# A change to a kernel

A Trainium2 kernel in Tile. Each change is traced through the code before it is run; then its result is given, and at the end why.

## The kernel

This version passes the check below. Parts that the changes do not touch are left out, as marked.

~~~python
from contextlib import ExitStack
import concourse.bass as bass
import concourse.tile as tile
from concourse import mybir
from concourse.masks import make_identity
from concourse._compat import with_exitstack
F32 = mybir.dt.float32
F16 = mybir.dt.float16
F32R = mybir.dt.float32r
BF16 = mybir.dt.bfloat16
I32 = mybir.dt.int32
AF = mybir.ActivationFunctionType
OP = mybir.AluOpType
AX = mybir.AxisListType
SLOPE = 0.2
EPS = 1e-5
ROUND = 1.5 * 2 ** 23
TINY = 1.1754943508222875e-38
def weave(main, n, side, m):
    done = 0
    for i, _ in enumerate(main):
        while done < m * (i + 1) // n:
            next(side, None)
            done += 1
    for _ in side:
        pass
def rows_of(ap, parts, n, offset=0):
    return bass.AP(tensor=ap.tensor, offset=ap.offset + offset, ap=[[0, parts], [1, n]])
@with_exitstack
def tile_sorted_graph(
    ctx: ExitStack,
    tc: tile.TileContext,
# ... lines 33 to 46 left out
):
    nc = tc.nc
    N, D = x.shape
    E = src.shape[0]
    NE = gate_W.shape[1]
    T = 125
    NT = N // T
    KF = D // 128
# ... lines 55 to 58 left out
    NB = (E + 127) // 128
    NC = (NB + 127) // 128
    ND, BITS = 5, 3
    SC = N // ND
    SB = SC // T
    assert SC == SB * T
    def edge(t, side):
        q = t / NT
        return E * q + side * 5.0 * (E * q * (1 - q)) ** 0.5
    window = [(max(0, int(edge(t, -1) // 128)), min(NB - 1, int((edge(t + 1, 1) - 1) // 128)))
              for t in range(NT)]
    assert (E // 32) << (BITS * (ND - 1)) < 1 << 24 or \
        max(hi - lo + 1 for lo, hi in window) * 128 << (BITS * (ND - 1)) <= 1 << 24
    const = ctx.enter_context(tc.tile_pool(name="const", bufs=1))
    adj = ctx.enter_context(tc.tile_pool(name="adj", bufs=1))
    node = ctx.enter_context(tc.tile_pool(name="node", bufs=NT))
    small = ctx.enter_context(tc.tile_pool(name="small", bufs=4))
    psum = ctx.enter_context(tc.tile_pool(name="psum", bufs=8, space=bass.MemoryType.PSUM))
    def bank(name):
        return psum.tile([128, 512], F32, name=name, tag="bank")
    def node_tile(name, pool, dtype=F32):
        return pool.tile([T, D], dtype, name=name, tag="node")
    def split(v, name, pool, relu=False):
        hi = node_tile(name + "_hi", pool, F32R)
        nc.scalar.activation(hi, v, AF.Relu if relu else AF.Copy)
        lo = node_tile(name + "_lo", pool, F32R)
        if relu:
            nc.vector.scalar_tensor_tensor(lo, v, 0.0, hi.bitcast(F32), op0=OP.max, op1=OP.subtract)
        else:
            nc.vector.tensor_sub(lo, v, hi.bitcast(F32))
        return hi, lo
    def load_w(w, name, pool):
        t = pool.tile([128, KF, D], F32, name=name, tag="w")
        nc.sync.dma_start(t, w.rearrange("(k p) n -> p k n", p=128))
        return t
    ident = const.tile([128, 128], F32, name="ident")
    make_identity(nc, ident)
    ones = const.tile([128, 128], F32, name="ones")
    nc.vector.memset(ones, 1.0)
    eps = const.tile([128, 1], F32, name="eps")
    nc.vector.memset(eps, EPS)
    blT = const.tile([128, 2 * NE * KF], F32, name="blT")
    gw_sb = const.tile([128, KF, NE], F32, name="gw_sb")
    gb = const.tile([T, NE], F32, name="gb")
    inv_col = const.tile([T, NT], F32, name="inv_col")
    deg = const.tile([T, NT], F32, name="deg")
    sums = const.tile([T, ND * len(chunks)], F32, name="sums")
    AT = adj.tile([T, NT, N], F32R, name="AT")
    AT32 = AT.bitcast(F32)
    def norms(tiles):
        n = len(tiles)
        mv = small.tile([T, NT, 2], F32, name="mv")
        for i, xt in enumerate(tiles):
            st = small.tile([T, 6], F32, name="st")
            nc.vector.bn_stats(st, xt)
            nc.vector.bn_aggr(mv[:, i, :], st)
        rs = small.tile([T, NT], F32, name="rs")
        nc.scalar.activation(rs[:, :n], mv[:, :n, 1], AF.Sqrt, bias=eps[:T, :])
        nc.vector.reciprocal(rs[:, :n], rs[:, :n])
        return [(mv[:, i, 0:1], rs[:, i:i + 1]) for i in range(n)]
    def normalize(o, xt, norm):
        nc.vector.tensor_scalar(o, xt, norm[0], norm[1], op0=OP.subtract, op1=OP.mult)
    def transposed(o, hT):
        p = bank("p_t")
        pv = p.rearrange("p (k n) -> p k n", k=KF)
        for k in range(KF):
            nc.tensor.transpose(pv[:, k, :T], o[:, k * 128:(k + 1) * 128], ident[:T, :T])
        nc.scalar.activation(hT, pv[:, :, :T], AF.Relu)
    def as_rows(p, columns):
        for i, s in enumerate(columns):
            nc.tensor.transpose(p[:, i * T:(i + 1) * T], s.to_broadcast([T, 128]), ident[:T, :T])
    att = tc.alloc_tile_pool(name="att", bufs=NT, side="right")
    sdb = att.tile([T, N], F32, name="sdb", bufs=1)
    gat = tc.alloc_tile_pool(name="gat", bufs=3, side="right")
    build = tc.alloc_tile_pool(name="build", bufs=1, side="right")
    hot = tc.alloc_tile_pool(name="hot", bufs=2, side="right")
    prep = tc.alloc_tile_pool(name="prep", bufs=1)
    raws = {}
    for name, ap in (("dst", dst), ("src", src)):
        raw = prep.tile([128, NC, 128], I32, name=f"raw_{name}")
# ... lines 139 to 149 left out
    NI = N + 128 - T
    iota = build.tile([128, NI], F16, name="iota")
    nc.gpsimd.iota(iota, pattern=[[1, NI]], base=0, channel_multiplier=0,
                   allow_small_or_imprecise_dtypes=True)
    SW = SC + 2
    RING = max(hi - lo + 1 for lo, hi in window) + 4
    ring = build.tile([128, RING, SW], BF16, name="ring")
    nc.gpsimd.memset(ring, 1.0)
    xs = []
    for t in range(NT):
        xt = node_tile(f"x{t}", node)
        nc.sync.dma_start(xt, x[t * T:(t + 1) * T, :])
        xs.append(xt)
    HD = D // 2
    W_sb = build.tile([128, KF, 2, HD + 1], F32, name="W_sb")
    for k in range(KF):
        nc.sync.dma_start(W_sb[:, k, :, :HD],
                          W[k * 128:(k + 1) * 128, :].rearrange("p (h n) -> p h n", h=2))
    a_b = prep.tile([128, 2, 2, HD], F32, name="a_b")
    nc.sync.dma_start(a_b.rearrange("p a h n -> p (a h n)"), rows_of(a, 128, 2 * D))
    bw_b = build.tile([128, 2, HD + 1], F32, name="bw_b")
    for h in range(2):
        nc.sync.dma_start(bw_b[:, h, :HD], rows_of(b_w, 128, HD, offset=h * HD))
    ba_b = prep.tile([128, 1], F32, name="ba_b")
    nc.sync.dma_start(ba_b, rows_of(b_a, 128, 1))
    nc.sync.dma_start(gw_sb, gate_W.rearrange("(k p) e -> p k e", p=128))
    nc.sync.dma_start(gb, rows_of(gate_b, T, NE))
    bl_sb = prep.tile([2 * NE * KF, 128], F32, name="bl_sb")
    nc.sync.dma_start(bl_sb, bl.rearrange("e l (m p) -> (e l m) p", p=128))
    idx = {}
    for name in ("dst", "src"):
        f = prep.tile([128, NC, 128], F32, name=f"f_{name}")
# ... lines 182 to 185 left out
        i = build.tile([128, NC * 128], F32, name=f"i_{name}")
        nc.vector.tensor_copy(i, p[:, :NC * 128])
        idx[name] = i
    low = build.tile([128, NC * 128], F32, name="low")
    val = build.tile([128, NC * 128], I32, name="val")
    q = prep.tile([128, NC * 128], F32, name="q")
    shift = 0.5 - 0.5 / SC
    nc.vector.tensor_scalar(q, idx["src"], 1.0 / SC, -shift, op0=OP.mult, op1=OP.add)
    nc.vector.tensor_scalar(q, q, ROUND, -ROUND, op0=OP.add, op1=OP.add)
    nc.vector.scalar_tensor_tensor(low, q, float(-SC), idx["src"], op0=OP.mult, op1=OP.add)
    nc.vector.tensor_scalar(val, q, float(BITS), 127.0, op0=OP.mult, op1=OP.add)
    nc.vector.tensor_scalar(val, val, 23, None, op0=OP.logical_shift_left)
    val = val.bitcast(F32)
    for half in range(2):
        junk = prep.tile([128, 2, HD], F32, name="junk", bufs=2)
        for k in range(KF):
            nc.vector.scalar_tensor_tensor(junk, W_sb[:, k, :, :HD], 1.0, a_b[:, half, :, :],
                                           op0=OP.mult, op1=OP.mult,
                                           accum_out=W_sb[:, k, half, HD:])
        nc.vector.scalar_tensor_tensor(junk, bw_b[:, :, :HD], 1.0, a_b[:, half, :, :],
                                       op0=OP.mult, op1=OP.mult, accum_out=bw_b[:, half, HD:])
    nc.vector.tensor_add(bw_b[:, 1, HD:], bw_b[:, 1, HD:], ba_b)
    p = bank("p_bl")
    nc.tensor.transpose(p[:, :2 * NE * KF], bl_sb, ident[:2 * NE * KF, :2 * NE * KF])
    nc.vector.tensor_copy(blT, p[:, :2 * NE * KF])
    hW = []
    xnorms = []
    def project(t):
        if t % 5 == 0:
            xnorms.extend(norms(xs[t:t + 5]))
        xn = hot.tile([T, D], F32, name="xn")
        normalize(xn, xs[t], xnorms[t])
        hT = hot.tile([128, KF, T], F32, name="hT")
        transposed(xn, hT)
        yield
        h = att.tile([T, 2, HD + 1], F32, name=f"hW{t}", tag="hW")
        for half in range(2):
            p = bank("p_h")
            for k in range(KF):
                nc.tensor.matmul(p[:T, :HD + 1], hT[:, k, :], W_sb[:, k, half, :],
                                 start=(k == 0), stop=(k == KF - 1))
            nc.vector.tensor_add(h[:, half, :], p[:T, :HD + 1], bw_b[:T, half, :])
        hW.append(h)
        yield
    def score_rows(ci):
        (t0, t1), c = chunks[ci], cols[ci]
        p = bank("p_row")
        as_rows(p, [hW[t][:, 0, HD:] for t in range(t0, t1)])
        nc.scalar.copy(sdb[:, c], p[:T, :(t1 - t0) * T])
    made = set()
    def count(ci):
        (t0, t1), c = chunks[ci], cols[ci]
        n = c.stop - c.start
        packT = hot.tile([T, SB, 512], I32, name="packT")
        for t in range(t0, t1):
            lo, hi = window[t]
            nb = hi - lo + 1
            hd = hot.tile([128, RING - 4, 128], BF16, name="hd")
            nc.vector.tensor_tensor(
                hd[:, :nb, :], iota[:, None, t * T:t * T + 128].to_broadcast([128, nb, 128]),
                idx["dst"][:, lo:hi + 1, None].to_broadcast([128, nb, 128]), op=OP.is_equal)
            yield
            p = bank("p_a")
            for j in range(lo, hi + 1):
                hs = ring[:, j % RING, :]
                if j not in made:
                    nc.vector.tensor_scalar(hs[:, :SC], iota[:, :SC], low[:, j:j + 1],
                                            val[:, j:j + 1], op0=OP.is_equal, op1=OP.mult)
                    made.add(j)
                nc.tensor.matmul(p[:, :SW], hd[:, j - lo, :], hs, start=(j == lo), stop=(j == hi))
                if (j - lo) % 4 == 3 and j < hi:
                    yield
            pack = hot.tile([T, SC], F32, name="pack")
            nc.scalar.copy(pack, p[:T, :SC])
            nc.scalar.copy(deg[:, t:t + 1], p[:T, SC:SC + 1])
            yield
            p = bank("p_x")
            for b in range(SB):
                nc.tensor.transpose(p[:T, b * T:(b + 1) * T], pack[:, b * T:(b + 1) * T],
                                    ident[:T, :T])
            nc.scalar.copy(packT[:, :, (t - t0) * T:(t - t0 + 1) * T],
                           p[:T, :SC].rearrange("p (b n) -> p b n", b=SB))
        for d in range(ND):
            dig = hot.tile([T, SB, 512], I32, name="dig")
            if d < ND - 1:
                nc.vector.tensor_scalar(dig[:, :, :n], packT[:, :, :n], BITS * d, (1 << BITS) - 1,
                                        op0=OP.logical_shift_right, op1=OP.bitwise_and)
            else:
                nc.vector.tensor_scalar(dig[:, :, :n], packT[:, :, :n], BITS * d, None,
                                        op0=OP.logical_shift_right)
            k = ci * ND + d
            nc.scalar.activation(AT[:, d * SB:(d + 1) * SB, c], dig[:, :, :n], AF.Copy,
                                 accum_out=sums[:, k:k + 1])
            yield
    def attend(ci):
        (t0, t1), c = chunks[ci], cols[ci]
        n = c.stop - c.start
        po = [bank("p_o") for _ in range(t0, t1)]
        den = gat.tile([T, 512], F32, name="den", bufs=2)
        ls = {}
        for s in range(NT + 1):
            if s < NT:
                z = gat.tile([T, 512], F32, name="z")
                nc.scalar.activation(z[:, :n], sdb[:, c], AF.Identity, bias=hW[s][:, 1, HD:])
                l = ls[s] = gat.tile([T, 512], F32, name="l")
                nc.vector.scalar_tensor_tensor(l[:, :n], z[:, :n], SLOPE, z[:, :n],
                                               op0=OP.mult, op1=OP.max)
                nc.scalar.activation(l[:, :n], l[:, :n], AF.Exp)
                yield
            if s > 0:
                P = gat.tile([T, 512], F32, name="P")
                nc.vector.tensor_mul(P[:, :n], ls.pop(s - 1)[:, :n], AT32[:, s - 1, c])
                if s == 1:
                    nc.gpsimd.tensor_copy(den[:, :n], P[:, :n])
                else:
                    nc.gpsimd.tensor_add(den[:, :n], den[:, :n], P[:, :n])
                for i in range(t1 - t0):
                    nc.tensor.matmul(po[i][:T, :], P[:, i * T:(i + 1) * T], hW[s - 1][:, :, :HD],
                                     start=(s == 1), stop=(s == NT))
                yield
        p = bank("p_den")
        for i in range(t1 - t0):
            nc.tensor.matmul(p[:T, i:i + 1], den[:, i * T:(i + 1) * T], ones[:T, :1],
                             start=True, stop=True)
        rden = small.tile([T, 4], F32, name="rden")
        nc.vector.tensor_scalar(rden[:, :t1 - t0], p[:T, :t1 - t0], TINY, None, op0=OP.max)
# ... lines 312 to 315 left out
        yield
    def second_norm(ci):
        (t0, t1), c = chunks[ci], cols[ci]
        p = bank("p_deg")
# ... lines 320 to 323 left out
        for t, norm in zip(range(t0, t1), found):
# ... lines 325 to 329 left out
            yield
    def gate(t):
        for k in range(KF):
            nc.tensor.matmul(pg[:, t, :], h2T[:, k, t * T:(t + 1) * T], gw_sb[:, k, :],
                             start=(k == 0), stop=(k == KF - 1))
        yield
    def in_turn(*tasks):
        for t in tasks:
            yield from t
    prep.release()
    def steps(ci):
        blocks = [window[t][1] - window[t][0] + 1 for t in range(*chunks[ci])]
        return sum(2 + (nb - 1) // 4 for nb in blocks) + ND
# ... lines 343 to 347 left out
    nc.vector.tensor_scalar(inv_col, deg, 1.0, None, op0=OP.max)
    nc.vector.reciprocal(inv_col, inv_col)
    nc.vector.tensor_reduce(sums[:, :1], sums, axis=AX.X, op=OP.add)
    p = bank("p_sum")
    nc.tensor.matmul(p[:T, :1], ones[:T, :T], sums[:, :1], start=True, stop=True)
    nc.vector.tensor_copy(total, p[:1, :1])
    hot.release()
    build.release()
    feat = ctx.enter_context(tc.tile_pool(name="feat", bufs=1))
    h2T = feat.tile([128, KF, N], F32, name="h2T", tag="feat")
    h2 = [None] * NT
    halves = tc.alloc_tile_pool(name="halves", bufs=2 * NT)
    inv = halves.tile([128, N], F32, name="inv", bufs=1)
# ... lines 361 to 363 left out
    early = range(chunks[2][0])
    weave(second_norm(2), 1 + 2 * (NT - len(early)), in_turn(*(gate(t) for t in early)), len(early))
    for t in range(len(early), NT):
        for _ in gate(t):
            pass
    gat.release()
    att.release()
    g = const.tile([T, NT, NE], F32, name="g")
    nc.vector.tensor_tensor(g, pg, gb[:, None, :].to_broadcast([T, NT, NE]), op=OP.add)
    gm = const.tile([T, NT], F32, name="gm")
    nc.vector.tensor_reduce(gm, g, axis=AX.X, op=OP.max)
    nc.vector.tensor_tensor(g, g, gm[:, :, None].to_broadcast([T, NT, NE]), op=OP.subtract)
    nc.scalar.activation(g, g, AF.Exp)
    nc.vector.tensor_reduce(gm, g, axis=AX.X, op=OP.add)
    nc.vector.reciprocal(gm, gm)
    nc.vector.tensor_tensor(g, g, gm[:, :, None].to_broadcast([T, NT, NE]), op=OP.mult)
    rank = const.tile([T, NE, NT], F32, name="rank")
    for e in range(NE):
        nc.vector.memset(rank[:, e, :], float(NE - 1 - e))
    for e in range(NE):
        for f in range(e + 1, NE):
            ge = small.tile([T, NT], F32, name="ge")
            nc.vector.tensor_tensor(ge, g[:, :, e], g[:, :, f], op=OP.is_ge)
            nc.vector.tensor_sub(rank[:, e, :], rank[:, e, :], ge)
            nc.vector.tensor_add(rank[:, f, :], rank[:, f, :], ge)
    gw = const.tile([T, NE, NT], F32, name="gw")
    for e in range(NE):
        nc.vector.scalar_tensor_tensor(gw[:, e, :], rank[:, e, :], 2.0, g[:, :, e],
                                       op0=OP.is_lt, op1=OP.mult)
    late = ctx.enter_context(tc.tile_pool(name="late", bufs=KF, side="right"))
    wts = ctx.enter_context(tc.tile_pool(name="wts", bufs=3, side="right"))
    agT = [late.tile([128, N], F32, name="agT") for _ in range(KF)]
    thirds = [slice(0, 418), slice(418, 834), slice(834, N)]
    for c in thirds:
        n = c.stop - c.start
        for m in range(KF):
            p = bank("p_ag")
            for s in range(NT):
                for i in range(2):
                    nc.tensor.matmul(p[:, :n], h2[s][i][:, m * 128:(m + 1) * 128], AT[:, s, c],
                                     start=(s == 0 and i == 0), stop=(s == NT - 1 and i == 1))
            nc.vector.tensor_mul(agT[m][:, c], p[:, :n], inv[:, c])
    halves.release()
    halves = ctx.enter_context(tc.tile_pool(name="halves2", bufs=2 * NT))
    late_node = ctx.enter_context(tc.tile_pool(name="late_node", bufs=5))
    for e in range(NE):
        wl0, wr0 = load_w(Wl[e, 0], "wl0", wts), load_w(Wr[e, 0], "wr0", wts)
        h1T = [late.tile([128, N], F32, name="h1T") for _ in range(KF)]
        for c in thirds:
            n = c.stop - c.start
            for m in range(KF):
                ms = slice(m * 128, (m + 1) * 128)
                p = bank("p_1")
                for k in range(KF):
                    nc.tensor.matmul(p[:, :n], wr0[:, k, ms], h2T[:, k, c], start=(k == 0),
                                     stop=False)
                for k in range(KF):
                    nc.tensor.matmul(p[:, :n], wl0[:, k, ms], agT[k][:, c], start=False,
                                     stop=(k == KF - 1))
                col = (2 * e) * KF + m
                nc.scalar.activation(h1T[m][:, c], p[:, :n], AF.Relu, bias=blT[:, col:col + 1])
        wl1, wr1 = load_w(Wl[e, 1], "wl1", wts), load_w(Wr[e, 1], "wr1", wts)
        b1 = node_tile("b1", late_node)
        nc.sync.dma_start(b1, rows_of(bl[e, 1], T, D))
        us = []
        for s in range(NT):
            p = bank("p_u")
            for k in range(KF):
                nc.tensor.matmul(p[:T, :], h1T[k][:, s * T:(s + 1) * T], wl1[:, k, :],
                                 start=(k == 0), stop=(k == KF - 1))
            us.append(split(p[:T, :], "u", halves))
        for t in range(NT):
            ts = slice(t * T, (t + 1) * T)
            p = bank("p_r")
            for k in range(KF):
                nc.tensor.matmul(p[:T, :], h1T[k][:, ts], wr1[:, k, :], start=(k == 0),
                                 stop=(k == KF - 1))
            own = node_tile("own", late_node)
            nc.vector.tensor_add(own, p[:T, :], b1)
            p = bank("p_2")
            for s in range(NT):
                for i in range(2):
                    nc.tensor.matmul(p[:T, :], AT[:, s, ts], us[s][i],
                                     start=(s == 0 and i == 0), stop=(s == NT - 1 and i == 1))
            y = node_tile("y", late_node)
            nc.vector.scalar_tensor_tensor(y, p[:T, :], inv_col[:, t:t + 1], own,
                                           op0=OP.mult, op1=OP.add)
            nc.scalar.activation(y, y, AF.Relu, scale=gw[:, e, t:t + 1])
            nc.gpsimd.tensor_add(xs[t], xs[t], y)
            if e == NE - 1:
                nc.sync.dma_start(out[t * T:(t + 1) * T, :], xs[t])
@with_exitstack
def tile_any_graph(
    ctx: ExitStack,
    tc: tile.TileContext,
    x: bass.AP,
# ... lines 460 to 471 left out
):
    nc = tc.nc
    N, D = x.shape
    E = src.shape[0]
    NE = gate_W.shape[1]
    T = 125
    NT = N // T
    KF = D // 128
# ... lines 480 to 483 left out
    JE = E // 128
    tail = E - JE * 128
    NJ = JE + (tail > 0)
    const = ctx.enter_context(tc.tile_pool(name="const", bufs=1))
    adj = ctx.enter_context(tc.tile_pool(name="adj", bufs=1))
    node = ctx.enter_context(tc.tile_pool(name="node", bufs=3 * NT))
    feat = ctx.enter_context(tc.tile_pool(name="feat", bufs=KF))
    wts = ctx.enter_context(tc.tile_pool(name="wts", bufs=3))
    small = ctx.enter_context(tc.tile_pool(name="small", bufs=4))
    psum = ctx.enter_context(tc.tile_pool(name="psum", bufs=8, space=bass.MemoryType.PSUM))
    def bank(name):
        return psum.tile([128, 512], F32, name=name, tag="bank")
    def node_tile(name):
        return node.tile([T, D], F32, name=name, tag="node")
    def load_w(w, name):
        t = wts.tile([128, KF, D], F32, name=name, tag="w")
        nc.sync.dma_start(t, w.rearrange("(k p) n -> p k n", p=128))
        return t
    ident = const.tile([128, 128], F32, name="ident")
    make_identity(nc, ident)
    ones = const.tile([128, 128], F32, name="ones")
    nc.vector.memset(ones, 1.0)
    blT = const.tile([128, 2 * NE * KF], F32, name="blT")
    gw_sb = const.tile([128, KF, NE], F32, name="gw_sb")
    gb = const.tile([T, NE], F32, name="gb")
    s_dst = const.tile([T, NT], F32, name="s_dst")
    s_src = const.tile([T, NT], F32, name="s_src")
    sdb = const.tile([T, N], F32, name="sdb")
    AT = [adj.tile([T, N], F32, name=f"AT{s}") for s in range(NT)]
    degp = const.tile([T, N], F32, name="degp")
    def layernorm(xt, o):
        st = small.tile([T, 6], F32, name="st")
        nc.vector.bn_stats(st, xt)
        mv = small.tile([T, 2], F32, name="mv")
        nc.vector.bn_aggr(mv, st)
        sd = small.tile([T, 1], F32, name="sd")
        nc.vector.tensor_scalar(sd, mv[:, 1:2], EPS, None, op0=OP.add)
        nc.scalar.activation(sd, sd, AF.Sqrt)
        rs = small.tile([T, 1], F32, name="rs")
        nc.vector.reciprocal(rs, sd)
        nc.vector.tensor_scalar(o, xt, mv[:, 0:1], rs, op0=OP.subtract, op1=OP.mult)
    def transposed(o, t, hT):
        p = bank("p_t")
        pv = p.rearrange("p (k n) -> p k n", k=KF)
        for k in range(KF):
            nc.tensor.transpose(pv[:, k, :T], o[:, k * 128:(k + 1) * 128], ident[:T, :T])
        for k in range(KF):
            nc.scalar.activation(hT[k][:, t * T:(t + 1) * T], pv[:, k, :T], AF.Relu)
    with tc.tile_pool(name="build", bufs=1) as build, tc.tile_pool(name="hot", bufs=4) as hot:
        idx = {}
        for name, ap in (("dst", dst), ("src", src)):
            raw = build.tile([128, JE], I32, name=f"raw_{name}")
            nc.sync.dma_start(raw, ap[:JE * 128].rearrange("(p j) -> p j", p=128))
            f = build.tile([128, NJ], F32, name=f"f_{name}")
            if tail:
                rt = build.tile([tail, 1], I32, name=f"tail_{name}")
# ... lines 540 to 544 left out
        NI = N + 6
        iota = build.tile([128, NI], F16, name="iota")
        nc.gpsimd.iota(iota, pattern=[[1, NI]], base=0, channel_multiplier=0,
                       allow_small_or_imprecise_dtypes=True)
        xs = []
# ... lines 550 to 554 left out
        bw_b = build.tile([T, D], F32, name="bw_b")
        nc.sync.dma_start(bw_b, rows_of(b_w, T, D))
        a_b = build.tile([T, 2 * D], F32, name="a_b")
        nc.sync.dma_start(a_b, rows_of(a, T, 2 * D))
        ba_b = build.tile([T, 1], F32, name="ba_b")
# ... lines 560 to 562 left out
        bl_sb = build.tile([2 * NE * KF, 128], F32, name="bl_sb")
        nc.sync.dma_start(bl_sb, bl.rearrange("e l (m p) -> (e l m) p", p=128))
        hW = []
        def project():
            hT = [feat.tile([128, N], F32, name="hT", tag="feat") for _ in range(KF)]
            p = bank("p_bl")
            nc.tensor.transpose(p[:, :2 * NE * KF], bl_sb, ident[:2 * NE * KF, :2 * NE * KF])
            nc.vector.tensor_copy(blT, p[:, :2 * NE * KF])
            for t in range(NT):
                xn = hot.tile([T, D], F32, name="xn", bufs=2)
                layernorm(xs[t], xn)
                transposed(xn, t, hT)
            for t in range(NT):
                p = bank("p_h")
                for k in range(KF):
                    nc.tensor.matmul(p[:T, :], hT[k][:, t * T:(t + 1) * T], W_sb[:, k, :],
                                     start=(k == 0), stop=(k == KF - 1))
                h = node_tile(f"hW{t}")
                nc.vector.tensor_add(h, p[:T, :], bw_b)
                hW.append(h)
                for s, half in ((s_dst, 0), (s_src, 1)):
                    junk = hot.tile([T, D], F32, name="junk", bufs=2)
                    nc.vector.scalar_tensor_tensor(junk, h, 1.0, a_b[:, half * D:(half + 1) * D],
                                                   op0=OP.mult, op1=OP.mult,
                                                   accum_out=s[:, t:t + 1])
            nc.vector.tensor_scalar(s_src, s_src, ba_b, None, op0=OP.add)
            for (t0, t1), c in zip(chunks, cols):
                p = bank("p_row")
                for t in range(t0, t1):
                    nc.tensor.transpose(p[:T, (t - t0) * T:(t - t0 + 1) * T],
                                        s_dst[:, t:t + 1].to_broadcast([T, T]), ident[:T, :T])
                nc.scalar.copy(sdb[:, c], p[:T, :(t1 - t0) * T])
        SW = 2 * T + 4
        for g in range(NT // 2):
            pa = [[bank("p_a") for _ in cols] for _ in range(2)]
            for j in range(NJ):
                hs = hot.tile([128, SW], F16, name="hs")
                nc.vector.tensor_scalar(hs, iota[:, g * 2 * T:g * 2 * T + SW],
                                        idx["src"][:, j:j + 1], None, op0=OP.is_equal)
                hd = hot.tile([128, N], F16, name="hd")
# ... lines 603 to 618 left out
    h2T = [feat.tile([128, N], F32, name="h2T", tag="feat") for _ in range(KF)]
    h2 = [None] * NT
    with tc.tile_pool(name="gat", bufs=3) as gat:
        for ci, ((t0, t1), c) in enumerate(zip(chunks, cols)):
            n = (t1 - t0) * T
            po = [bank("p_o") for _ in range(t0, t1)]
            den = gat.tile([T, 512], F32, name="den", bufs=2)
            for s in range(NT):
                z = gat.tile([T, 512], F32, name="z")
                nc.scalar.activation(z[:, :n], sdb[:, c], AF.Identity, bias=s_src[:, s:s + 1])
                l = gat.tile([T, 512], F32, name="l")
# ... lines 630 to 632 left out
                P = gat.tile([T, 512], F32, name="P")
# ... lines 634 to 643 left out
            inv = gat.tile([T, 512], F32, name="inv", bufs=1)
# ... lines 645 to 650 left out
            rden = small.tile([T, 4], F32, name="rden")
# ... lines 652 to 671 left out
    g = const.tile([T, NT, NE], F32, name="g")
    nc.vector.tensor_tensor(g, pg, gb[:, None, :].to_broadcast([T, NT, NE]), op=OP.add)
    gm = const.tile([T, NT], F32, name="gm")
    nc.vector.tensor_reduce(gm, g, axis=AX.X, op=OP.max)
    nc.vector.tensor_tensor(g, g, gm[:, :, None].to_broadcast([T, NT, NE]), op=OP.subtract)
    nc.scalar.activation(g, g, AF.Exp)
    nc.vector.tensor_reduce(gm, g, axis=AX.X, op=OP.add)
    nc.vector.reciprocal(gm, gm)
    nc.vector.tensor_tensor(g, g, gm[:, :, None].to_broadcast([T, NT, NE]), op=OP.mult)
    rank = const.tile([T, NE, NT], F32, name="rank")
    for e in range(NE):
        nc.vector.memset(rank[:, e, :], float(NE - 1 - e))
    for e in range(NE):
        for f in range(e + 1, NE):
            ge = small.tile([T, NT], F32, name="ge")
# ... lines 687 to 689 left out
    gw = const.tile([T, NE, NT], F32, name="gw")
# ... lines 691 to 693 left out
    late = ctx.enter_context(tc.tile_pool(name="late", bufs=KF))
    agT = [late.tile([128, N], F32, name="agT") for _ in range(KF)]
# ... lines 696 to 703 left out
    for e in range(NE):
        wl0, wr0 = load_w(Wl[e, 0], "wl0"), load_w(Wr[e, 0], "wr0")
        h1T = [late.tile([128, N], F32, name="h1T") for _ in range(KF)]
# ... lines 707 to 719 left out
        wl1, wr1 = load_w(Wl[e, 1], "wl1"), load_w(Wr[e, 1], "wr1")
        b1 = node_tile("b1")
        nc.sync.dma_start(b1, rows_of(bl[e, 1], T, D))
        us = []
# ... lines 724 to 745 left out
def tile_gat_then_moe_sage(ctx: ExitStack, tc: tile.TileContext, *args):
    nc = tc.nc
    flag = ctx.enter_context(tc.tile_pool(name="flag", bufs=1))
    total = flag.tile([1, 1], I32, name="total")
    tile_sorted_graph(tc, *args, total)
    E = args[1].shape[0]
    counted = nc.values_load(total[:1, :1], min_val=0, max_val=1 << 24,
                             skip_runtime_bounds_check_because="it is compared, and addresses nothing")
    with tc.If(counted != E):
        tile_any_graph(tc, *args)
_INS = ["x", "src", "dst", "L0_gnn_W", "L0_gnn_b_w", "L0_gnn_a", "L0_gnn_b_a", "L1_gnn_gate_W",
        "L1_gnn_gate_b", "L1_gnn_Wl", "L1_gnn_bl", "L1_gnn_Wr"]
_OUT = ((1250, 512), "float32")
def kernel(**inputs):
# ... lines 760 to 766 left out
    for name in _INS:
        v = _np.ascontiguousarray(inputs[name])
        arrays[f"in_{name}_dram"] = v
        args.append(nc.dram_tensor(f"in_{name}_dram", v.shape, _mybir.dt.from_np(v.dtype),
                                   kind="ExternalInput").ap())
    args.append(nc.dram_tensor("out_dram", _OUT[0], _mybir.dt.from_np(_np.dtype(_OUT[1])),
# ... lines 773 to 778 left out
~~~

## The check

Each version is built for the chip and then run in the instruction-level simulator with its race detector on. The run must end, and the outputs must be finite and agree with the reference within bounds. A version can fail by a data race, a semaphore race, a deadlock, NaN or inf, wrong values, a read of memory that it has not written, or a refusal by the build. The simulator fills memory that was never written with NaN and refuses most reads of bytes that still belong to an earlier tile. Tile gives a tile its slot at its first write; tiles of one tag take their slots in the order in which the code first writes them, while other ready work may be reordered; a deadlock over slots is found when the kernel is built. The race detector takes semaphore waits and drains, with what follows from them, as order. Queue order serves between TensorE's matmuls and transposes, except in the row-tile case below; on another engine it does not order a compute instruction's write after an earlier compute instruction's read, whatever the distance. It also counts as data races, when nothing orders them, two engines on one PSUM bank and 32-partition quadrant, reads included; two matmuls from different row tiles of one tiling mode into one bank and quadrant; and two Pool instructions in which different Q7 cores both read or both write the same 16 partitions, the cores being counted from each operand's start partition. A wait on an engine's compute instruction covers its earlier compute instructions. Most reads of SBUF or PSUM bytes last written under another tensor's name are refused, padding included.

## Change 1, to the kernel above

~~~diff
--- before.py
+++ after.py
@@ -9,6 +9,7 @@
 F32R = mybir.dt.float32r
 BF16 = mybir.dt.bfloat16
 I32 = mybir.dt.int32
+U32 = mybir.dt.uint32
 AF = mybir.ActivationFunctionType
 OP = mybir.AluOpType
 AX = mybir.AxisListType
@@ -70,9 +71,11 @@
     assert (E // 32) << (BITS * (ND - 1)) < 1 << 24 or \
         max(hi - lo + 1 for lo, hi in window) * 128 << (BITS * (ND - 1)) <= 1 << 24
     const = ctx.enter_context(tc.tile_pool(name="const", bufs=1))
-    adj = ctx.enter_context(tc.tile_pool(name="adj", bufs=1))
-    node = ctx.enter_context(tc.tile_pool(name="node", bufs=NT))
     small = ctx.enter_context(tc.tile_pool(name="small", bufs=4))
+    dram = ctx.enter_context(tc.tile_pool(name="dram", bufs=1, space=bass.MemoryType.DRAM))
+    feat = ctx.enter_context(tc.tile_pool(name="feat", bufs=1, side="right"))
+    adj = tc.alloc_tile_pool(name="adj", bufs=1)
+    node = tc.alloc_tile_pool(name="node", bufs=NT)
     psum = ctx.enter_context(tc.tile_pool(name="psum", bufs=8, space=bass.MemoryType.PSUM))
     def bank(name):
         return psum.tile([128, 512], F32, name=name, tag="bank")
@@ -91,18 +94,26 @@
         t = pool.tile([128, KF, D], F32, name=name, tag="w")
         nc.sync.dma_start(t, w.rearrange("(k p) n -> p k n", p=128))
         return t
+    SLOTS = 128
+    NS = -(-N // SLOTS)
+    packs = dram.tile([N, SC], F32, name="packs")
+    slots = dram.tile([SLOTS * NE * NS, 4], F32, name="slots")
     ident = const.tile([128, 128], F32, name="ident")
     make_identity(nc, ident)
     ones = const.tile([128, 128], F32, name="ones")
     nc.vector.memset(ones, 1.0)
     eps = const.tile([128, 1], F32, name="eps")
     nc.vector.memset(eps, EPS)
-    blT = const.tile([128, 2 * NE * KF], F32, name="blT")
     gw_sb = const.tile([128, KF, NE], F32, name="gw_sb")
     gb = const.tile([T, NE], F32, name="gb")
     inv_col = const.tile([T, NT], F32, name="inv_col")
     deg = const.tile([T, NT], F32, name="deg")
     sums = const.tile([T, ND * len(chunks)], F32, name="sums")
+    ones_h = const.tile([128, 128], BF16, name="ones_h")
+    nc.vector.memset(ones_h, 1.0)
+    many = const.tile([1, NE], I32, name="many")
+    slot = const.tile([SLOTS, NE * NS, 4], F32, name="slot")
+    reads = const.tile([SLOTS, NE * NS], U32, name="reads")
     AT = adj.tile([T, NT, N], F32R, name="AT")
     AT32 = AT.bitcast(F32)
     def norms(tiles):
@@ -127,8 +138,9 @@
     def as_rows(p, columns):
         for i, s in enumerate(columns):
             nc.tensor.transpose(p[:, i * T:(i + 1) * T], s.to_broadcast([T, 128]), ident[:T, :T])
-    att = tc.alloc_tile_pool(name="att", bufs=NT, side="right")
-    sdb = att.tile([T, N], F32, name="sdb", bufs=1)
+    att = tc.alloc_tile_pool(name="att", bufs=1, side="right")
+    sdb = att.tile([T, N], F32, name="sdb")
+    hW = feat.tile([T, NT, 2, D // 2 + 1], F32, name="hW", tag="second")
     gat = tc.alloc_tile_pool(name="gat", bufs=3, side="right")
     build = tc.alloc_tile_pool(name="build", bufs=1, side="right")
     hot = tc.alloc_tile_pool(name="hot", bufs=2, side="right")
@@ -153,8 +165,21 @@
                    allow_small_or_imprecise_dtypes=True)
     SW = SC + 2
     RING = max(hi - lo + 1 for lo, hi in window) + 4
-    ring = build.tile([128, RING, SW], BF16, name="ring")
+    first = feat.tile([128, KF * N], F32, name="first", tag="first")
+    ring = first[:, :RING * SW // 2].bitcast(BF16).rearrange("p (r n) -> p r n", r=RING)
+    spare = first[:, RING * SW // 2:]
     nc.gpsimd.memset(ring, 1.0)
+    empty = spare[:, 2 * D:2 * D + NE * NS * 4].bitcast(I32).rearrange("p (j w) -> p j w", w=4)
+    nc.gpsimd.memset(empty, 0)
+    nc.gpsimd.memset(empty[:, :, 0], N)
+    rec = const.tile([T, 2, NT, 4], F32, name="rec")
+    nc.gpsimd.memset(rec, 0.0)
+    for r in range(2):
+        nc.gpsimd.iota(rec.bitcast(I32)[:, r, :, 0], pattern=[[T, NT]], base=0, channel_multiplier=1)
+    before = const.tile([T, T], BF16, name="before")
+    nc.gpsimd.memset(before, 1.0)
+    nc.gpsimd.affine_select(before, before, pattern=[[1, T]], compare_op=OP.is_gt, fill=0.0, base=0,
+                            channel_multiplier=-1)
     xs = []
     for t in range(NT):
         xt = node_tile(f"x{t}", node)
@@ -165,7 +190,7 @@
     for k in range(KF):
         nc.sync.dma_start(W_sb[:, k, :, :HD],
                           W[k * 128:(k + 1) * 128, :].rearrange("p (h n) -> p h n", h=2))
-    a_b = prep.tile([128, 2, 2, HD], F32, name="a_b")
+    a_b = spare[:, :2 * D].rearrange("p (a h n) -> p a h n", a=2, h=2)
     nc.sync.dma_start(a_b.rearrange("p a h n -> p (a h n)"), rows_of(a, 128, 2 * D))
     bw_b = build.tile([128, 2, HD + 1], F32, name="bw_b")
     for h in range(2):
@@ -174,8 +199,8 @@
     nc.sync.dma_start(ba_b, rows_of(b_a, 128, 1))
     nc.sync.dma_start(gw_sb, gate_W.rearrange("(k p) e -> p k e", p=128))
     nc.sync.dma_start(gb, rows_of(gate_b, T, NE))
-    bl_sb = prep.tile([2 * NE * KF, 128], F32, name="bl_sb")
-    nc.sync.dma_start(bl_sb, bl.rearrange("e l (m p) -> (e l m) p", p=128))
+    nc.sync.dma_start(slots.rearrange("(p j) w -> p (j w)", p=SLOTS),
+                      empty.rearrange("p j w -> p (j w)").bitcast(F32))
     idx = {}
     for name in ("dst", "src"):
         f = prep.tile([128, NC, 128], F32, name=f"f_{name}")
@@ -197,7 +222,7 @@
     nc.vector.tensor_scalar(val, val, 23, None, op0=OP.logical_shift_left)
     val = val.bitcast(F32)
     for half in range(2):
-        junk = prep.tile([128, 2, HD], F32, name="junk", bufs=2)
+        junk = prep.tile([128, 2, HD], F32, name="junk")
         for k in range(KF):
             nc.vector.scalar_tensor_tensor(junk, W_sb[:, k, :, :HD], 1.0, a_b[:, half, :, :],
                                            op0=OP.mult, op1=OP.mult,
@@ -205,10 +230,6 @@
         nc.vector.scalar_tensor_tensor(junk, bw_b[:, :, :HD], 1.0, a_b[:, half, :, :],
                                        op0=OP.mult, op1=OP.mult, accum_out=bw_b[:, half, HD:])
     nc.vector.tensor_add(bw_b[:, 1, HD:], bw_b[:, 1, HD:], ba_b)
-    p = bank("p_bl")
-    nc.tensor.transpose(p[:, :2 * NE * KF], bl_sb, ident[:2 * NE * KF, :2 * NE * KF])
-    nc.vector.tensor_copy(blT, p[:, :2 * NE * KF])
-    hW = []
     xnorms = []
     def project(t):
         if t % 5 == 0:
@@ -218,19 +239,18 @@
         hT = hot.tile([128, KF, T], F32, name="hT")
         transposed(xn, hT)
         yield
-        h = att.tile([T, 2, HD + 1], F32, name=f"hW{t}", tag="hW")
+        h = hW[:, t]
         for half in range(2):
             p = bank("p_h")
             for k in range(KF):
                 nc.tensor.matmul(p[:T, :HD + 1], hT[:, k, :], W_sb[:, k, half, :],
                                  start=(k == 0), stop=(k == KF - 1))
             nc.vector.tensor_add(h[:, half, :], p[:T, :HD + 1], bw_b[:T, half, :])
-        hW.append(h)
         yield
     def score_rows(ci):
         (t0, t1), c = chunks[ci], cols[ci]
         p = bank("p_row")
-        as_rows(p, [hW[t][:, 0, HD:] for t in range(t0, t1)])
+        as_rows(p, [hW[:, t, 0, HD:] for t in range(t0, t1)])
         nc.scalar.copy(sdb[:, c], p[:T, :(t1 - t0) * T])
     made = set()
     def count(ci):
@@ -258,6 +278,7 @@
             pack = hot.tile([T, SC], F32, name="pack")
             nc.scalar.copy(pack, p[:T, :SC])
             nc.scalar.copy(deg[:, t:t + 1], p[:T, SC:SC + 1])
+            nc.sync.dma_start(packs[t * T:(t + 1) * T, :], pack)
             yield
             p = bank("p_x")
             for b in range(SB):
@@ -286,7 +307,7 @@
         for s in range(NT + 1):
             if s < NT:
                 z = gat.tile([T, 512], F32, name="z")
-                nc.scalar.activation(z[:, :n], sdb[:, c], AF.Identity, bias=hW[s][:, 1, HD:])
+                nc.scalar.activation(z[:, :n], sdb[:, c], AF.Identity, bias=hW[:, s, 1, HD:])
                 l = ls[s] = gat.tile([T, 512], F32, name="l")
                 nc.vector.scalar_tensor_tensor(l[:, :n], z[:, :n], SLOPE, z[:, :n],
                                                op0=OP.mult, op1=OP.max)
@@ -300,7 +321,7 @@
                 else:
                     nc.gpsimd.tensor_add(den[:, :n], den[:, :n], P[:, :n])
                 for i in range(t1 - t0):
-                    nc.tensor.matmul(po[i][:T, :], P[:, i * T:(i + 1) * T], hW[s - 1][:, :, :HD],
+                    nc.tensor.matmul(po[i][:T, :], P[:, i * T:(i + 1) * T], hW[:, s - 1, :, :HD],
                                      start=(s == 1), stop=(s == NT))
                 yield
         p = bank("p_den")
@@ -353,8 +374,7 @@
     nc.vector.tensor_copy(total, p[:1, :1])
     hot.release()
     build.release()
-    feat = ctx.enter_context(tc.tile_pool(name="feat", bufs=1))
-    h2T = feat.tile([128, KF, N], F32, name="h2T", tag="feat")
+    h2T = feat.tile([128, KF, N], F32, name="h2T", tag="first")
     h2 = [None] * NT
     halves = tc.alloc_tile_pool(name="halves", bufs=2 * NT)
     inv = halves.tile([128, N], F32, name="inv", bufs=1)
@@ -368,6 +388,8 @@
             pass
     gat.release()
     att.release()
+    for t in range(NT):
+        nc.sync.dma_start(out[t * T:(t + 1) * T, :], xs[t])
     g = const.tile([T, NT, NE], F32, name="g")
     nc.vector.tensor_tensor(g, pg, gb[:, None, :].to_broadcast([T, NT, NE]), op=OP.add)
     gm = const.tile([T, NT], F32, name="gm")
@@ -386,13 +408,54 @@
             nc.vector.tensor_tensor(ge, g[:, :, e], g[:, :, f], op=OP.is_ge)
             nc.vector.tensor_sub(rank[:, e, :], rank[:, e, :], ge)
             nc.vector.tensor_add(rank[:, f, :], rank[:, f, :], ge)
-    gw = const.tile([T, NE, NT], F32, name="gw")
-    for e in range(NE):
-        nc.vector.scalar_tensor_tensor(gw[:, e, :], rank[:, e, :], 2.0, g[:, :, e],
-                                       op0=OP.is_lt, op1=OP.mult)
-    late = ctx.enter_context(tc.tile_pool(name="late", bufs=KF, side="right"))
-    wts = ctx.enter_context(tc.tile_pool(name="wts", bufs=3, side="right"))
-    agT = [late.tile([128, N], F32, name="agT") for _ in range(KF)]
+    chosen = const.tile([T, NE, NT], BF16, name="chosen")
+    nc.vector.tensor_scalar(chosen, rank, 2.0, None, op0=OP.is_lt)
+    def number_slots():
+        p = bank("p_n")
+        nc.tensor.matmul(p[:T, :NE * NT], before, chosen.rearrange("p e t -> p (e t)"),
+                         start=True, stop=True)
+        nc.tensor.matmul(p[:T, NE * NT:2 * NE * NT], ones_h[:T, :T],
+                         chosen.rearrange("p e t -> p (e t)"), start=True, stop=True)
+        pv = p[:T, :2 * NE * NT].rearrange("p (a e t) -> p a e t", a=2, e=NE)
+        off = const.tile([T, NE, NT + 1], F32, name="off")
+        nc.vector.memset(off[:, :, 0], 0.0)
+        for t in range(NT):
+            nc.vector.tensor_add(off[:, :, t + 1], off[:, :, t], pv[:, 1, :, t])
+        nc.vector.tensor_copy(many, off[:1, :, NT])
+        at = const.tile([T, NE, NT], F32, name="at")
+        nc.vector.tensor_add(at, pv[:, 0], off[:, :, :NT])
+        qt = const.tile([T, NE, NT], F32, name="qt")
+        nc.vector.tensor_scalar(qt, at, 1.0 / SLOTS, -(0.5 - 0.25 / SLOTS), op0=OP.mult, op1=OP.add)
+        nc.vector.tensor_scalar(qt, qt, ROUND, -ROUND, op0=OP.add, op1=OP.add)
+        nc.vector.tensor_scalar(qt, qt, float(1 - SLOTS * NE * NS), None, op0=OP.mult)
+        nc.vector.scalar_tensor_tensor(at, at, float(NE * NS), qt, op0=OP.mult, op1=OP.add)
+        for e in range(1, NE):
+            nc.vector.tensor_scalar(at[:, e, :], at[:, e, :], float(e * NS), None, op0=OP.add)
+        where = const.tile([T, 2, NT], F32, name="where")
+        for r in range(2):
+            mine = const.tile([T, NE, NT], F32, name="mine")
+            nc.vector.scalar_tensor_tensor(mine, rank, float(r), at, op0=OP.is_equal, op1=OP.mult)
+            nc.vector.tensor_reduce(where[:, r, :], mine.rearrange("p e t -> p t e"), axis=AX.X,
+                                    op=OP.add)
+            nc.vector.scalar_tensor_tensor(mine.rearrange("p e t -> p t e"),
+                                           rank.rearrange("p e t -> p t e"), float(r), g,
+                                           op0=OP.is_equal, op1=OP.mult)
+            nc.vector.tensor_reduce(rec[:, r, :, 1], mine.rearrange("p e t -> p t e"), axis=AX.X,
+                                    op=OP.add)
+            nc.vector.tensor_copy(rec[:, r, :, 2], inv_col)
+        to = const.tile([T, 2, NT], U32, name="to")
+        nc.vector.tensor_copy(to, where)
+        for r in range(2):
+            for t in range(NT):
+                nc.gpsimd.indirect_dma_start(
+                    slots, bass.IndirectOffsetOnAxis(to[:, r, t:t + 1], 0), rec[:, r, t, :], None,
+                    bounds_check=SLOTS * NE * NS - 1, oob_is_err=False)
+        nc.sync.dma_start(slot.rearrange("p j w -> p (j w)"),
+                          slots.rearrange("(p j) w -> p (j w)", p=SLOTS))
+        nc.vector.tensor_scalar(reads, slot[:, :, 0].bitcast(I32), N - 1, None, op0=OP.min)
+    wts = ctx.enter_context(tc.tile_pool(name="wts", bufs=6, side="right"))
+    w0 = load_w(Wl[0, 0], "wl0", wts), load_w(Wr[0, 0], "wr0", wts)
+    agT = feat.tile([128, KF, N], F32, name="agT", tag="second")
     thirds = [slice(0, 418), slice(418, 834), slice(834, N)]
     for c in thirds:
         n = c.stop - c.start
@@ -402,56 +465,113 @@
                 for i in range(2):
                     nc.tensor.matmul(p[:, :n], h2[s][i][:, m * 128:(m + 1) * 128], AT[:, s, c],
                                      start=(s == 0 and i == 0), stop=(s == NT - 1 and i == 1))
-            nc.vector.tensor_mul(agT[m][:, c], p[:, :n], inv[:, c])
+            nc.vector.tensor_mul(agT[:, m, c], p[:, :n], inv[:, c])
+        if c is thirds[0]:
+            number_slots()
+    counts = [nc.values_load(many[:1, e:e + 1], min_val=0, max_val=N,
+                             skip_runtime_bounds_check_because="it is compared, and addresses nothing")
+              for e in range(NE)]
     halves.release()
-    halves = ctx.enter_context(tc.tile_pool(name="halves2", bufs=2 * NT))
-    late_node = ctx.enter_context(tc.tile_pool(name="late_node", bufs=5))
+    node.release()
+    adj.release()
+    h1p = ctx.enter_context(tc.tile_pool(name="h1p", bufs=2 * NT + 2))
+    rows = ctx.enter_context(tc.tile_pool(name="rows", bufs=4))
+    sel = ctx.enter_context(tc.tile_pool(name="sel", bufs=2))
+    def fetch_counts(j):
+        a = sel.tile([SLOTS, SC], F32, name="asel", bufs=3)
+        nc.gpsimd.indirect_dma_start(a, None, packs, bass.IndirectOffsetOnAxis(reads[:, j:j + 1], 0))
+        return a
+    def unpack(a):
+        p = bank("p_as")
+        pv = p[:T, :SB * SLOTS].rearrange("p (b n) -> p b n", b=SB)
+        for b in range(SB):
+            nc.tensor.transpose(pv[:, b, :], a[:, b * T:(b + 1) * T], ident)
+        packed = sel.tile([T, SB, SLOTS], I32, name="packed")
+        nc.scalar.copy(packed, pv)
+        AS = sel.tile([T, NT, SLOTS], F32R, name="AS")
+        for d in range(ND):
+            dig = sel.tile([T, SB, SLOTS], I32, name="digs")
+            if d < ND - 1:
+                nc.vector.tensor_scalar(dig, packed, BITS * d, (1 << BITS) - 1,
+                                        op0=OP.logical_shift_right, op1=OP.bitwise_and)
+            else:
+                nc.vector.tensor_scalar(dig, packed, BITS * d, None, op0=OP.logical_shift_right)
+            nc.scalar.copy(AS[:, d * SB:(d + 1) * SB, :], dig)
+        return AS
+    def fetch_own(j, h1):
+        r = sel.tile([SLOTS, D], F32, name="hsel", bufs=3)
+        nc.gpsimd.indirect_dma_start(r, None, h1, bass.IndirectOffsetOnAxis(reads[:, j:j + 1], 0))
+        return r
+    def features(v, name, func):
+        p = bank(f"p_{name}")
+        pv = p.rearrange("p (k n) -> p k n", k=KF)
+        for k in range(KF):
+            nc.tensor.transpose(pv[:, k, :], v[:, k * 128:(k + 1) * 128], ident)
+        o = sel.tile([128, KF, SLOTS], F32, name=name)
+        nc.scalar.activation(o, pv, func)
+        return o
     for e in range(NE):
-        wl0, wr0 = load_w(Wl[e, 0], "wl0", wts), load_w(Wr[e, 0], "wr0", wts)
-        h1T = [late.tile([128, N], F32, name="h1T") for _ in range(KF)]
-        for c in thirds:
-            n = c.stop - c.start
-            for m in range(KF):
-                ms = slice(m * 128, (m + 1) * 128)
-                p = bank("p_1")
-                for k in range(KF):
-                    nc.tensor.matmul(p[:, :n], wr0[:, k, ms], h2T[:, k, c], start=(k == 0),
-                                     stop=False)
-                for k in range(KF):
-                    nc.tensor.matmul(p[:, :n], wl0[:, k, ms], agT[k][:, c], start=False,
-                                     stop=(k == KF - 1))
-                col = (2 * e) * KF + m
-                nc.scalar.activation(h1T[m][:, c], p[:, :n], AF.Relu, bias=blT[:, col:col + 1])
+        wl0, wr0 = w0
         wl1, wr1 = load_w(Wl[e, 1], "wl1", wts), load_w(Wr[e, 1], "wr1", wts)
-        b1 = node_tile("b1", late_node)
-        nc.sync.dma_start(b1, rows_of(bl[e, 1], T, D))
-        us = []
-        for s in range(NT):
-            p = bank("p_u")
-            for k in range(KF):
-                nc.tensor.matmul(p[:T, :], h1T[k][:, s * T:(s + 1) * T], wl1[:, k, :],
-                                 start=(k == 0), stop=(k == KF - 1))
-            us.append(split(p[:T, :], "u", halves))
+        b0 = rows.tile([T, D], F32, name="b0", bufs=2)
+        nc.sync.dma_start(b0, rows_of(bl[e, 0], T, D))
+        b1 = rows.tile([SLOTS, D], F32, name="b1", bufs=2)
+        nc.sync.dma_start(b1, rows_of(bl[e, 1], SLOTS, D))
+        if e + 1 < NE:
+            w0 = load_w(Wl[e + 1, 0], "wl0", wts), load_w(Wr[e + 1, 0], "wr0", wts)
+        asel = {i: fetch_counts(e * NS + i) for i in range(2)}
+        h1 = dram.tile([N, D], F32, name="h1", bufs=2)
+        hs = []
         for t in range(NT):
             ts = slice(t * T, (t + 1) * T)
-            p = bank("p_r")
+            p = bank("p_1")
             for k in range(KF):
-                nc.tensor.matmul(p[:T, :], h1T[k][:, ts], wr1[:, k, :], start=(k == 0),
+                nc.tensor.matmul(p[:T, :], h2T[:, k, ts], wr0[:, k, :], start=(k == 0), stop=False)
+            for k in range(KF):
+                nc.tensor.matmul(p[:T, :], agT[:, k, ts], wl0[:, k, :], start=False,
                                  stop=(k == KF - 1))
-            own = node_tile("own", late_node)
-            nc.vector.tensor_add(own, p[:T, :], b1)
-            p = bank("p_2")
-            for s in range(NT):
-                for i in range(2):
-                    nc.tensor.matmul(p[:T, :], AT[:, s, ts], us[s][i],
-                                     start=(s == 0 and i == 0), stop=(s == NT - 1 and i == 1))
-            y = node_tile("y", late_node)
-            nc.vector.scalar_tensor_tensor(y, p[:T, :], inv_col[:, t:t + 1], own,
-                                           op0=OP.mult, op1=OP.add)
-            nc.scalar.activation(y, y, AF.Relu, scale=gw[:, e, t:t + 1])
-            nc.gpsimd.tensor_add(xs[t], xs[t], y)
-            if e == NE - 1:
-                nc.sync.dma_start(out[t * T:(t + 1) * T, :], xs[t])
+            v = rows.tile([T, D], F32, name="v")
+            nc.vector.tensor_add(v, p[:T, :], b0)
+            nc.sync.dma_start(h1[ts, :], v)
+            hs.append(split(v, "h1", h1p, relu=True))
+            if t == NT - 3:
+                AS = unpack(asel.pop(0))
+        own = fetch_own(e * NS, h1)
+        with ExitStack() as nest:
+            for i in range(NS):
+                nest.enter_context(tc.If(counts[e] > i * SLOTS))
+                j = e * NS + i
+                r, A = own, AS
+                if i + 1 < NS:
+                    own = fetch_own(j + 1, h1)
+                if i + 2 < NS:
+                    asel[i + 2] = fetch_counts(j + 2)
+                p = bank("p_s")
+                for s in range(NT):
+                    for f in range(2):
+                        nc.tensor.matmul(p, A[:, s, :], hs[s][f], start=(s == 0 and f == 0),
+                                         stop=(s == NT - 1 and f == 1))
+                agg = sel.tile([SLOTS, D], F32, name="agg")
+                nc.vector.tensor_scalar(agg, p, slot[:, j, 2:3], None, op0=OP.mult)
+                if i > 0:
+                    rT = features(r, "rT", AF.Relu)
+                if i + 1 < NS:
+                    AS = unpack(asel.pop(i + 1))
+                gT = features(agg, "gT", AF.Copy)
+                if i == 0:
+                    rT = features(r, "rT", AF.Relu)
+                p = bank("p_y")
+                for n, (fT, w) in enumerate(((gT, wl1), (rT, wr1)) if i == 0 else
+                                            ((rT, wr1), (gT, wl1))):
+                    for k in range(KF):
+                        nc.tensor.matmul(p, fT[:, k, :], w[:, k, :], start=(n == 0 and k == 0),
+                                         stop=(n == 1 and k == KF - 1))
+                y = sel.tile([SLOTS, D], F32, name="y", bufs=3)
+                nc.vector.tensor_add(y, p, b1)
+                nc.scalar.activation(y, y, AF.Relu, scale=slot[:, j, 1:2])
+                nc.gpsimd.indirect_dma_start(
+                    out, bass.IndirectOffsetOnAxis(slot[:, j, 0:1].bitcast(U32), 0), y, None,
+                    bounds_check=N - 1, oob_is_err=False, compute_op=OP.add)
 @with_exitstack
 def tile_any_graph(
     ctx: ExitStack,
~~~

### Trace

1. The diff, in order.
 - Pools: `feat` moves to the right side with tags `first` and `second`; `adj` and `node` become releasable; a DRAM pool holds `packs [1250,250]` and `slots [128*NE*10,4]`.
 - `const` gains `ones_h`, `many`, `slot`, `reads`, `rec`, `before`; `blT` goes.
 - `hW` becomes one tile; `ring`, `a_b` and `empty` become views of `first`.
 - `count` stores `pack` to `packs`; `h2T` takes tag `first`, `agT` tag `second`.
 - `xs` is written to `out` early.
 - `number_slots` assigns slots and scatters records; the expert loop runs layer 2 only on selected rows, under nested `tc.If`, with an accumulating scatter into `out`.

2. Do the views of `first` fit without overlap? `SC`=250, `SW`=252, so `ring` takes RING*126 words of `KF*N`=5000. `a_b` takes 1024 more, then `empty` NE*40. With NE=4 RING may be 30. E is not printed; at E=20000 the middle window is about 2700 edges, 22 to 23 blocks, RING about 27: 3402+1024+160=4586, which fits. `SW` is even, so the word boundary is exact.

3. Who writes those bytes first? `memset(ring, 1.0)`, two memsets on `empty`, a DMA into `a_b`. All carry the name `first`. `h2T` shares the tag with one slot; its first write comes in `second_norm`, after the count matmuls that last read `ring`, and Tile holds it for that release. `hW` (20560 B) and `agT` (20000 B) share `second` likewise; `agT` is written after `attend` has read `hW`.

4. Space. During build `feat` takes 40560 B. It replaces `hW` tiles 20560, ring about 13600, `a_b` 4096, one `junk` 2048 and `bl_sb` 512, about 40800. Growth is therefore only the `const` additions, around 2 to 3 KB. Late phase: `feat` 40560, `wts` 6*8192=49152, `h1p` 22*2048=45056, `rows` 16384, `sel` 3000+2048+10240+2048+6144+4096+4096+4096+6144=41912; sum 193064, plus `const` and `small` near 6 KB, against about 208 KiB. It fits.

5. Is the pool order a stack? Left: const, small, adj, node, prep, halves; releases run prep, halves, node, adj. Right: feat, att, gat, build, hot; releases hot, build, gat, att, then `wts`. Both are last-in first-out. The `out` DMAs that read `xs` precede `node.release()`, which waits for them.

6. Slot numbers. `affine_select` keeps 1 where i-p>0, so `before` as stationary gives the count of chosen p<i. The second matmul into the same bank has `start=True`; the Trainium skill's PSUM page says this clears bits, not data, and neither group accumulates further, so the first result stays. `off` is a running sum over t. For at=127: 0.9922-0.4980=0.494, rounds to 0; at=128: 0.502, rounds to 1; at=0 gives 0. Row = at*NE*NS + q*(1-128*NE*NS) + e*NS = (at-128q)*NE*NS + e*NS + q, which matches `"(p j) w -> p (j w)"`. At most 128*NE*NS, far below 2^24, so fp32 is exact.

7. Ranks are a permutation, so for r=0,1 one expert per node matches; `where` and the gate column are single nonzero sums. `rec` column 0 is int32 t*T+p by `iota`, column 2 `inv_col`, column 3 zero. Nothing in `rec` is unwritten. `mine` has one slot and is reused for r=1 after its readers; no later code holds the first one.

8. Unfilled slots: the initial DMA writes index 1250 and zeros. The scatters hit unique rows, and `slots` is a Tile DRAM tile, so initial write, scatters and read-back are ordered by Tile. `reads`=min(index,1249) stays in bounds. The final scatter uses the raw index 1250 against `bounds_check=N - 1` with `oob_is_err=False`, so padding rows drop. Each real row appears once per expert, so there is no duplicate index in one DMA.

9. Accumulating scatters: could two of them, or the early `out` store, overlap? A node has two experts, hence two read-modify-writes of one row. The DMA page of the Trainium skill warns that an overlapping accumulate loses data and that the completion semaphore must be awaited. All go through `out`, and Tile tracks RAW/WAR/WAW by access history and issues the waits; the scatter is issued from GpSimd, the only legal queue for accumulate. This closes, resting on Tile's tracking of `out`.

10. Gathered counts. `packs` row is a destination, columns are low source indices. `unpack` transposes [128,125] into [125,128], two per bank; digit d lands at s=d*2+b, matching `AT[:, d * SB:(d + 1) * SB, c]`. All `packs` and `h1` rows are stored before the gathers, ordered as DRAM tiles. `AS` and `hs` are both F32R; output [128,512] is one bank.

11. Math: `agg` = inv*(A·relu(h1)), then times wl1, plus relu(own)·wr1 plus b1; relu scaled by a nonnegative gate. The old order was A·(h1·wl1)*inv. Equal up to rounding. `h1` stores pre-relu `v`; `features(r, ..., AF.Relu)` and `split(relu=True)` both apply relu.

12. Slots across trips. `asel` (3): 0 and 1 fetched; 0 consumed at t=7; i=0 fetches 2, unpacks 1; i=7 fetches 9; i=8 unpacks 9; i=9 none. `hsel` (3) needs two, `AS` (2) needs two. `h1p` 22 against 20 per expert: expert e+1's third tile waits for e's nest, which needs nothing later. `wts` 6: w0 pair, wl1/wr1, next pair; e=1's wl1 takes a slot of e=0's w0 pair, freed after `p_1`. No cycle.

13. Skipped branches: does a tile written under If i escape? `own` and `AS` from trip i are read only inside the If of trip i+1, which is nested; after the nest both are rebuilt outside. `own` for i=0 is fetched outside. Nested conditions decrease monotonically, so a partial run covers ceil(count/128) blocks. `many` is loaded after `number_slots`.

14. Left-out lines in `attend`, `second_norm` and `kernel` are not guessed at. Engines: GpSimd never touches PSUM in the new code; VectorE instructions have at most one PSUM tensor input, `at` with `pv[:, 0]` and `off` included.

15. Forecast: no failing line was found. The riskiest new access is the accumulating scatter into `out` across experts, closed by Tile's dependency tracking on that tensor; the nested conditionals and tight SBUF are the remaining doubt. A pass is expected.

Verdict before the run: it passes the check (chance of passing: 73 in 100).

### Result

The version deadlocked.

~~~text
DeadlockException: Deadlock detected!
Tile hsel_2394 (needed by I-2393, BassTileConditionalBlock from kernel.py::540) is waiting for a slot of tag 'hsel' (without tag= or offset=, a tile's tag is its name) of pool 'sel' (bufs=3); only 2 of that tag's slots are held (by hsel_2307, hsel_2312), but this control-flow block can't start until as many are free as its body uses.
If the tiles on a line above must be live at the same time, raise bufs= for their tag or give some of them another tag.
  line 894, in kernel: with _tile.TileContext(nc) as tc:
~~~

## Trying a fix

The message: the conditional block I-2393 needs `hsel_2394`; `hsel_2307` and `hsel_2312` hold two of three slots, and the one left is fewer than its body uses. By creation order these are likely trip 1's block and expert 0's `own` for trips 2, 0 and 1. Change 1's `nest.enter_context` puts every later trip inside the current If. An `own` fetched outside an If and read inside it is held until that block ends, hence through all deeper trips. `hsel` therefore gathers up to ten tiles, not two. `AS` (bufs=2) and `asel` (bufs=3) are carried across the same way. Ten slots of each would not fit in SBUF. The repair tried here ends each trip's holds before the next: sibling Ifs, with later trips' fetches and unpacking inside their own If.

~~~diff
--- before.py
+++ after.py
@@ -520,5 +520,5 @@
         if e + 1 < NE:
             w0 = load_w(Wl[e + 1, 0], "wl0", wts), load_w(Wr[e + 1, 0], "wr0", wts)
-        asel = {i: fetch_counts(e * NS + i) for i in range(2)}
+        asel = fetch_counts(e * NS)
         h1 = dram.tile([N, D], F32, name="h1", bufs=2)
         hs = []
@@ -536,15 +536,11 @@
             hs.append(split(v, "h1", h1p, relu=True))
             if t == NT - 3:
-                AS = unpack(asel.pop(0))
+                AS = unpack(asel)
         own = fetch_own(e * NS, h1)
-        with ExitStack() as nest:
-            for i in range(NS):
-                nest.enter_context(tc.If(counts[e] > i * SLOTS))
+        for i in range(NS):
+            with tc.If(counts[e] > i * SLOTS):
                 j = e * NS + i
-                r, A = own, AS
-                if i + 1 < NS:
-                    own = fetch_own(j + 1, h1)
-                if i + 2 < NS:
-                    asel[i + 2] = fetch_counts(j + 2)
+                r = own if i == 0 else fetch_own(j, h1)
+                A = AS if i == 0 else unpack(fetch_counts(j))
                 p = bank("p_s")
                 for s in range(NT):
@@ -556,6 +552,4 @@
                 if i > 0:
                     rT = features(r, "rT", AF.Relu)
-                if i + 1 < NS:
-                    AS = unpack(asel.pop(i + 1))
                 gT = features(agg, "gT", AF.Copy)
                 if i == 0:
~~~

Each later If writes and reads one tile each of `hsel`, `asel` and `AS`, and carries none to another If. Trip 0 alone reads two made outside, one `hsel` and one `AS`, within bufs. The conditions fall with `i`, so sibling Ifs run the same trips. No pool grows. Remaining risk: a fault that the deadlock hid, in the indirect DMAs or in the accumulation into `out`, neither of which the run reached. A pass is somewhat likelier than not. Chance of passing: 66 in 100.

The patched version passed the check.

The run confirms that with sibling Ifs, and later trips' fetches inside them, the deadlock is gone in the check; the patched version was not run on a chip. It does not show how long a slot is held, nor test `asel` or `AS` alone. The patch cures the fault. For every trip after the first of an expert it gives up fetching `own` rows and unpacking one trip ahead, and fetching counts two trips ahead.

## Why change 1 failed

The rule that decides the case is in the message: as it puts it, this control-flow block can't start until as many slots of the tag `hsel` are free as its body uses. It fits Tile's treatment of an `If`, which is scheduled as one discrete unit. How many slots the block asks for, and which deeper calls it counts, is not printed.

Before the change no printed line of `tile_sorted_graph` opened an `If`. Its pool tiles rotated in an unrolled loop, where a slot comes free after the tile's last reader.

On a chip. The build stops while the instructions are being ordered, so no program exists and nothing reaches a chip.

On a chip. The build stops while the instructions are being ordered, so no program exists and nothing reaches a chip.

The trace in hindsight. Step 12 went wrong: "`hsel` (3) needs two, `AS` (2) needs two ... No cycle." It counted tiles live at one moment, as in an unrolled loop, and assumed that a slot could be freed and retaken between trips. The `ExitStack` keeps every `tc.If` open, so the trips are not sequential blocks.

Step 13 saw that `own` crosses into the nested block but tested only whether the value was valid, never what the block needs free on entry. The printed code gave the count: one `hsel` tile outside the nest and nine inside it, one in each block while `i + 1 < NS`, against three buffers. The forecast named the nested conditionals only as a leftover doubt. The byte sums of step 4 recount correctly.

To carry over. When rotating pool tiles are allocated inside a control-flow block such as a `tc.If`, nested or not, compare the slots already held at the block's entry with what its body asks of that tag, counting every tile that the block or a deeper one still reads as held. Peak liveness per trip is not enough.
